# A change to a kernel

A Trainium2 kernel in raw Bass. Each change is traced through the code before it is run; then its result is given, and at the end why.

## The inputs

From the reference program:

~~~python
kernel_name = 'mk_xattn_ffn_d1_seqx_r4_2a1544'
~~~

The reference program's inputs, by name, type and shape:

~~~text
x: float32 [16, 100, 512]
ctx_2048: float32 [16, 361, 512]
L0_xattn_Wq: float32 [512, 512]
L0_xattn_bq: float32 [512]
L0_xattn_Wkv: float32 [512, 1024]
L0_xattn_bkv: float32 [1024]
L0_xattn_Wp: float32 [512, 512]
L0_xattn_bp: float32 [512]
L0_ffn_w13: float32 [2816, 512]
L0_ffn_w2: float32 [512, 1408]
L0_ffn_norm_w: float32 [1408]
~~~

## The kernel

This version passes the check below. Parts that the changes do not touch are left out, as marked.

~~~python
from contextlib import ExitStack
import numpy as np
# ... lines 3 to 9 stand in the diff
P = 128
TOK, C, KEYS, H, HD = 1600, 512, 5776, 16, 32
FF = 1408
NK = C // P
NF = FF // P
NT = -(-TOK // P)
LAST = TOK - (NT - 1) * P
FULL = NT - 1
NU = -(-KEYS // P)
ULAST = KEYS - (NU - 1) * P
KP = NU * P
GH = 4
NG = H // GH
GC = GH * HD
PAIRT = 2 * FULL + 1
NA = H // 2 * PAIRT
PHASE = GH // 2 * PAIRT
PARTS = 3
# ... lines 28 to 33 stand in the diff
CW = [min(CHUNK, KEYS - c) for c in range(0, KEYS, CHUNK)]
NC_ = len(CW)
ODD_HEAD_AT, EVEN_HEAD_AT = [1, 3, 5, 6, 8], [13, 14, 16, 18, 20]
OUT_AT = 11
# ... lines 38 to 44 stand in the diff
DEEP = 4
W2_SPLIT = [(0, 4), (4, 8), (8, NF)]
RING = 4
MAGIC = 12582912.0
LN255 = float(np.log(255.0))
EPS = 1e-5
F16_UNIT = float(2.0 ** 24)
# ... lines 52 to 58 left out
STEP_OF_UNIT = plan_units()
# ... lines 60 to 67 left out
class Chain:
    def __init__(self, eng, sem):
        self.eng, self.sem, self.n = eng, sem, 0
    def mark(self, ins):
        self.n += 1
        ins.then_inc(self.sem, 1)
    def sync(self):
        self.eng.wait_ge(self.sem, self.n)
    def link(self, ins):
        self.mark(ins)
        self.sync()
def build(nc, x, ctxt, ctxl, Wq, bq, Wkv, bkv, Wp, bp, w13T, w2T, norm_w, eye, Qd, Kd, Vd, Od, out):
    ctx = ExitStack()
    with ctx:
        def sb(name, shape, dt):
            return ctx.enter_context(nc.sbuf_tensor(name, shape, dt))
# ... lines 84 to 107 stand in the diff
            return scope.enter_context(nc.sbuf_tensor(name, [P] + shape, dt))[:]
# ... lines 109 to 118 stand in the diff
        for r in (1, 0, 2):
            KT[r] = tmp(f"KT{r}", [KEYS], BF16)
        QT = ring("QT", 3, [NT * P], BF16)
        with ExitStack() as early:
            WQ = tmp("WQ", [NK, C], F32, early)
            XT = ring("XT", 2, [C], F32, early)
            XN = ring("XN", 2, [C], F32, early)
            XNT = ring("XNT", 2, [NK, P], F32, early)
            QF = tmp("QF", [H, HD], F32, early)
            QG = tmp("QG", [H, HD], F32, early)
            QS = ring("QS", 2, [H, P], BF16, early)
            BQ = tmp("BQ", [C], F32, early)
        S = ring("S", 2, [KP], F32)
# ... lines 132 to 138 stand in the diff
        stage.close()
        stage = ExitStack()
        ctx.enter_context(stage)
        WP = tmp("WP", [NK, C], F32, stage)
# ... lines 143 to 146 left out
        W13 = tmp("W13", [NK, WPARTS, 2 * FF], F32R, stage)
        W2 = tmp("W2", [NF, WPARTS, C], F32R, stage)
        XIF = tmp("XIF", [NK, P], F32R, stage)
# ... lines 150 to 156 stand in the diff
        Y = tmp("Y", [C], F32, stage)
        XI = ring("XI", 2, [C], BF16, stage)
        XIT = tmp("XIT", [NK, P], BF16, stage)
        TG = tmp("TG", [FF], F32, stage)
        G = tmp("G", [FF], F32, stage)
        IQ = tmp("IQ", [FF], BF16, stage)
        IQT = tmp("IQT", [NF, P], BF16, stage)
        YO = ring("YO", 2, [C], F32, stage)
# ... lines 165 to 172 stand in the diff
        M = {n: sem(n) for n in names}
        s_ct = [sem(f"s_ct{r}") for r in range(RING)]
        s_kt = [sem(f"s_kt{r}") for r in range(3)]
        s_qt = [sem(f"s_qt{r}") for r in range(3)]
        s_tr = [sem(f"s_tr{r}") for r in range(2)]
        s_vq = [sem(f"s_vq{r}") for r in range(3)]
        block = ctx.enter_context(nc.Block())
        x_v = x
        wkv_v = Wkv.rearrange("(k p) c -> p k c", p=P)
        def unit_rows(u):
            return ULAST if u == NU - 1 else P
        def unit_bank(g, u):
            if g == 0 or STEP_OF_UNIT[g, u] < 0:
                return (PO if u % 2 else PK)[:, 0:2 * GC]
            half = g * NU + u - first_of_step(g, u)
            return PK[:, half * 2 * GC:(half + 1) * 2 * GC]
# ... lines 189 to 193 left out
        def last_of_step(g, u):
            a, b = UNITS[STEP_OF_UNIT[g, u]][-1]
            return a * NU + b
        def stored_v(kb):
            return (kb - NBT) // 2 + 1
# ... lines 199 to 207 stand in the diff
                k = g * NU + u
                n = unit_rows(u)
                if k >= RING:
                    sp.wait_ge(M["s_ku"], k - RING + 1)
# ... lines 212 to 224 stand in the diff
                    sp.dma_start(Kd[g, KEYS - ULAST:KEYS], KS[0:ULAST, full]).then_inc(M["s_kl"], 16)
# ... lines 226 to 245 stand in the diff
                    sp.wait_ge(M["s_xn"], t - 1)
                if t < FULL:
# ... lines 248 to 252 left out
            def load_head(h, piece):
# ... lines 254 to 264 left out
                sp.dma_start_transpose(KT[h % 3][:, c0:c0 + w].rearrange("p (a n) -> p a n", a=1),
                                       Kd[h // GH, c0:c0 + w, h % GH, :]).then_inc(s_kt[h % 3], 16)
            load_x(0)
            load_wg(0)
            for u in range(RING):
                load_unit(0, u)
            sp.dma_start(ident[:, :], eye).then_inc(M["s_w"], 16)
# ... lines 272 to 277 stand in the diff
                if t + 3 < NT:
# ... lines 279 to 282 left out
                if t == NT - 1:
                    load_wg(1)
                    for u in UNITS[-1]:
# ... lines 286 to 295 stand in the diff
                sp.dma_start(Od[:, 2 * HD * p:2 * HD * (p + 1)].rearrange("(t p) c -> p t c", p=P),
                             AO[p % 2]).then_inc(M[f"s_ao{p % 2}"], 16)
            def load_w13(k, e):
                cols = slice(e * 2 * FF // WSP, (e + 1) * 2 * FF // WSP)
                sp.dma_start(W13F[:, k, cols], w13T[k * P:(k + 1) * P, cols]).then_inc(M[f"f_w{k % 2}"], 16)
# ... lines 301 to 306 stand in the diff
            for i in range(NA):
                p, j = divmod(i, PAIRT)
                for g, u in UNITS.get(i + 3, []):
                    if u == 0:
                        load_wg(g)
# ... lines 312 to 321 stand in the diff
                    k = i - WP_AT
                    sp.dma_start(WP[:, k, :], Wp[k * P:(k + 1) * P, :]).then_inc(M["f_c"], 16)
                if i == WP_AT:
                    sp.dma_start(BP, bp.partition_broadcast(P)).then_inc(M["f_c"], 16)
# ... lines 326 to 329 left out
                    load_head(2 * p + 1, ODD_HEAD_AT.index(j))
# ... lines 331 to 340 stand in the diff
                for e in range(WSP):
                    load_w13(k, e)
            sp.wait_ge(M["s_pv"], NA)
# ... lines 344 to 388 left out
        def _(pe):
            def unit(g, u, slices=range(NK)):
                k = g * NU + u
                n = unit_rows(u)
                if 0 in slices:
                    pe.wait_ge(s_ct[k % RING], 16 * (k // RING + 1))
                    if u == 0:
                        pe.wait_ge(M["s_wg"], 16 * (g + 1))
                        pe.wait_ge(M["s_wg1"], 16 * (g + 1))
# ... lines 398 to 408 stand in the diff
            def x_transpose(t):
                pe.wait_ge(M["s_xn"], t + 1)
                if t:
                    pe.wait_ge(M["s_tpe"], t)
                for c in range(NK):
                    last = pe.transpose(PS[0][:, c * P:(c + 1) * P], XN[t % 2][:, c * P:(c + 1) * P], ident[:, :])
                last.then_inc(M["s_tp"], 1)
            x_transpose(0)
            for t in range(NT):
# ... lines 418 to 420 left out
                for c in range(NK):
                    last = pe.matmul(PS[1][:, 0:C], XNT[t % 2][:, c, :], WQ[:, c, :],
# ... lines 423 to 430 left out
            def scores(i, c):
# ... lines 432 to 439 left out
                for f in range(0, CW[c], 512):
                    w = min(512, CW[c] - f)
                    for h, q0, r, p0 in segs:
                        last = pe.matmul(PS[n % 2][p0:p0 + r, f:f + w], QT[h % 3][0:PARTS * HD, q0:q0 + r],
                                         KT[h % 3][0:PARTS * HD, c * CHUNK + f:c * CHUNK + f + w],
                                         start=True, stop=True)
                last.then_inc(M["s_qk"], 1)
            def values(i, part):
                _, segs = tile_of(i)
                g = i // PHASE
                h = segs[0][0] % GH
                w = HD * len(segs)
# ... lines 452 to 460 stand in the diff
                                     VI[g % 2][:, u, h * HD:h * HD + w], start=(u == 0), stop=(u == NU - 1))
                last.then_inc(M["s_pv"] if part == NPV - 1 else M["s_pvp"], 1)
# ... lines 463 to 472 left out
            def transposes(t):
# ... lines 474 to 478 left out
                for c in range(NK):
                    last = pe.transpose(PO[:, c * P:c * P + n], OL[t % 2][0:n, c * P:(c + 1) * P], ident[0:n, 0:n])
                last.then_inc(M["f_tp"], 1)
            def expand(t, half):
# ... lines 483 to 487 left out
                for f in range(0, FF, 512):
                    w = min(512, FF - f)
                    for c in range(NK):
                        if t == 0 and half == 0 and f == 0:
                            pe.wait_ge(M["f_lo"], c + 1)
                        for a in range(WPARTS):
                            last = pe.matmul(PS[half][0:n, f:f + w], XIF[:, c, 0:n],
# ... lines 495 to 501 stand in the diff
                if s < NT:
# ... lines 503 to 508 left out
                    for c in range(NK):
                        last = pe.matmul(PK[0:n, :], OT[:, c, 0:n], WP[:, c, :], start=(c == 0), stop=(c == NK - 1))
# ... lines 511 to 515 left out
                if 0 <= s - 3:
# ... lines 517 to 524 left out
                    for k in range(NF):
                        for a in range(WPARTS):
                            last = pe.matmul(PK[0:n, :], IQF[:, k, 0:n], W2[:, k, a, :],
# ... lines 528 to 534 left out
        def _(act):
            def unit_out(g, u):
                k = g * NU + u
                n = unit_rows(u)
                kb = g * NBT + u // NB
# ... lines 540 to 556 stand in the diff
                act.activation(sd[:, t % 2, 0:1], mv[:, t % 2, 1:2], ACT.Sqrt).then_inc(M["s_act"], 1)
            def x_transposed(t):
                act.wait_ge(M["s_tp"], t + 1)
                if t >= 2:
                    act.wait_ge(M["s_q"], t - 1)
                act.activation(XNT[t % 2].rearrange("p a b -> p (a b)"), PS[0][:, 0:C], ACT.Copy).then_inc(M["s_tpe"], 1)
# ... lines 563 to 567 left out
            for t in range(NT):
                if t + 2 < NT:
                    x_sqrt(t + 2)
                if t + 1 < NT:
# ... lines 572 to 577 stand in the diff
                j = i % PAIRT
                act.wait_ge(M["s_pv"], i + 1)
# ... lines 580 to 590 left out
            for i in range(NA + LAG - 1):
                if i < NA:
                    act.wait_ge(M["s_mx"], i + 1)
# ... lines 594 to 601 stand in the diff
                    values_out(i - LAG + 1)
            def split_hi(n):
# ... lines 604 to 606 left out
                else:
                    act.wait_ge(M["f_w2"], 16)
                    lo, hi = W2_SPLIT[n - NK]
# ... lines 610 to 643 left out
        @block.vector
# ... lines 645 to 694 stand in the diff
                j = t % 2
                v.wait_ge(M[f"s_x{j}"], 16 * (t // 2 + 1) + (16 if t == FULL else 0))
                link(v.bn_stats(st[:, j, 0:6], XT[j]))
                link(v.bn_aggr(mv[:, j, :], st[:, j, 0:6]))
                v.tensor_scalar(mv[:, j, 1:2], mv[:, j, 1:2], EPS, None, ALU.add).then_inc(M["s_sd"], 1)
# ... lines 700 to 703 left out
                v.tensor_scalar(XN[j], XT[j], mv[:, j, 0:1], sd[:, j, 1:2], ALU.subtract, ALU.mult).then_inc(M["s_xn"], 1)
# ... lines 705 to 709 left out
            for t in range(NT):
# ... lines 711 to 715 left out
                v.wait_ge(M["s_q"], t + 1)
                qf = QF.rearrange("p h d -> p (h d)")
                v.tensor_tensor(qf, PS[1][:, 0:C], BQ, ALU.add).then_inc(M["s_qe"], 1)
                v.wait_ge(M["s_qe"], t + 1)
# ... lines 720 to 726 stand in the diff
                if t >= 2:
                    v.wait_ge(M[f"s_qd{j}"], 16 * (t // 2))
                v.tensor_scalar(QS[j][:, :, 0:PARTS * HD].rearrange("p h (a d) -> p h a d", a=PARTS),
                                QG.unsqueeze(2).to_broadcast([P, H, PARTS, HD]), -MAGIC, None,
                                ALU.add).then_inc(M["s_qs"], 1)
                if t == NBT - 1:
                    finish(batch(0, t))
            for m in range(2):
                sl = slice(m * LAST, (m + 1) * LAST)
# ... lines 736 to 748 stand in the diff
                v.memset(S[a][:, KEYS:KP], PAD_SCORE).then_inc(M["s_pad"], 1)
            for i in range(NA):
# ... lines 751 to 755 left out
                for c in range(NC_):
# ... lines 757 to 764 left out
                    if c == 1:
                        if i in v_step_of:
                            v_step(v_step_of[i])
                        if i % PAIRT == 4 and i > PAIRT:
                            pr = i // PAIRT - 1
# ... lines 770 to 777 stand in the diff
                if n < NK:
                    w, f = W13[:, n:n + 1], W13F[:, n:n + 1]
                else:
                    lo, hi = W2_SPLIT[n - NK]
# ... lines 782 to 857 left out
                    split_lo(NK + s)
# ... lines 859 to 938 stand in the diff
                gp.wait_ge(M["s_rz"], p + 1)
                r = RZ[:, p * PAIRT:(p + 1) * PAIRT]
                for m in range(2):
# ... lines 942 to 949 stand in the diff
                if part == 0:
                    gp.wait_ge(s_tr[i % 2], 16 * (i // 2 + 1))
                if i >= 2:
                    gp.wait_ge(*((M["s_pv"], i - 1) if part == NPV - 1 else (M["s_pvp"], (NPV - 1) * (i - 2) + part + 1)))
                gp.tensor_copy(PT[i % 2][:, 2 * t0:2 * t1, :].rearrange("p (t b) q -> p t b q", b=2),
                               PP[i % 2][:, t0:t1, :].bitcast(U8).rearrange("p t (q b) -> p t b q", b=2)).then_inc(M["s_un"], 1)
            def split_w13(k):
                w = W13[:, k]
                gp.wait_ge(M[f"f_w{k % 2}"], 16 * WSP * (k // 2 + 1))
                gp.tensor_scalar(w[:, 0, :], W13F[:, k, :], 1.0, 0.0, ALU.mult, ALU.add).then_inc(M["f_hi"], 1)
# ... lines 960 to 982 stand in the diff
            for _, work, args in sorted(todo, key=lambda w: w[0]):
                work(*args)
            normalise(H // 2 - 1)
            gp.wait_ge(M["f_c"], 16 * (NK + 1))
# ... lines 987 to 1017 left out
def kernel(x, ctx_2048, L0_xattn_Wq, L0_xattn_bq, L0_xattn_Wkv, L0_xattn_bkv, L0_xattn_Wp, L0_xattn_bp,
# ... lines 1019 to 1023 left out
    arrays = {
# ... lines 1025 to 1027 left out
        "Wq": f(L0_xattn_Wq), "bq": f(L0_xattn_bq), "Wkv": f(L0_xattn_Wkv), "bkv": f(L0_xattn_bkv),
        "Wp": f(L0_xattn_Wp), "bp": f(L0_xattn_bp),
# ... lines 1030 to 1041 stand in the diff
    build(nc, *args, *scratch, out)
    r = run_bass_kernel_spmd(nc, [arrays], core_ids=[0])
    return r.results[0]["out"].reshape(16, TOK // 16, C)
~~~

## The check

Each version is built for the chip and then run in the instruction-level simulator with its race detector on. The run must end, and the outputs must be finite and agree with the reference within bounds. A version can fail by a data race, a semaphore race, a deadlock, NaN or inf, wrong values, a read of memory that it has not written, or a refusal by the build. The simulator fills memory that was never written with NaN and refuses most reads of bytes that still belong to an earlier tile. The race detector takes semaphore waits and drains, with what follows from them, as order. Queue order serves between TensorE's matmuls and transposes, except in the row-tile case below; on another engine it does not order a compute instruction's write after an earlier compute instruction's read, whatever the distance. It also counts as data races, when nothing orders them, two engines on one PSUM bank and 32-partition quadrant, reads included; two matmuls from different row tiles of one tiling mode into one bank and quadrant; and two Pool instructions in which different Q7 cores both read or both write the same 16 partitions, the cores being counted from each operand's start partition. A wait on an engine's compute instruction covers its earlier compute instructions. Most reads of SBUF or PSUM bytes last written under another tensor's name are refused, padding included.

## Change 1, to the kernel above

~~~diff
--- before.py
+++ after.py
@@ -3,7 +3,7 @@
 import concourse.bass as bass
 from concourse import mybir
 F32, BF16, F16 = mybir.dt.float32, mybir.dt.bfloat16, mybir.dt.float16
-U8, U16, F32R = mybir.dt.uint8, mybir.dt.uint16, mybir.dt.float32r
+I8, U8, U16, F32R = mybir.dt.int8, mybir.dt.uint8, mybir.dt.uint16, mybir.dt.float32r
 ALU = mybir.AluOpType
 ACT = mybir.ActivationFunctionType
 X = mybir.AxisListType.X
@@ -28,6 +28,8 @@
 WPARTS = 2
 PV_PART = (0, 12, 24, 36, NU)
 NPV = len(PV_PART) - 1
+VT_LO = (0, 16, 32)
+K_CAST, K_SPLIT, K_STORE = 1, 2, 3
 LAG = 4
 PAD_SCORE = 1.0e30
 CHUNK = 1536
@@ -38,7 +40,6 @@
 NB = 4
 BATCH = [list(range(b, min(b + NB, NU))) for b in range(0, NU, NB)]
 NBT = len(BATCH)
-V_BY_DVE = NBT // 2
 WSP = 4
 WP_AT = (NG - 1) * PHASE + 4
 EARLY_W = {0: WP_AT + NK, 1: NA - PAIRT + 2}
@@ -84,24 +85,24 @@
         def sem(name):
             return ctx.enter_context(nc.semaphore(name))
         ident = sb("ident", [P, P], F32)
-        bkv_b = sb("bkv_b", [P, 2, 2, GC], F32)
+        e0 = sb("e0", [P, P], F32)
+        bk_b = sb("bk_b", [P, 2, GC], F32)
+        BV = sb("BV", [P, NG], F32)
+        SV = sb("SV", [P, NG], F32)
+        VMX = sb("VMX", [P, 2, NBT], F32)
+        VS3 = sb("VS3", [P, 2, 3], F32)
         SQN = sb("SQN", [P, NT, H], F32)
         SQP = sb("SQP", [P, H // 2], F32)
-        SVB = sb("SVB", [P, C], F32)
         ZB = sb("ZB", [P, NA], F32)
         RZ = sb("RZ", [P, NA], F32)
-        VM = sb("VM", [P, GC], F32)
-        VT = sb("VT", [P, GC], F32)
-        VA = sb("VA", [P, GC], F32)
-        VR = sb("VR", [P, GC], F32)
         MN = sb("MN", [P, 2, NC_], F32)
-        MS = sb("MS", [P, 2, NC_], F32)
-        L255 = sb("L255", [P, NC_], F32)
+        MS = sb("MS", [P, 2, 1], F32)
+        MJ = sb("MJ", [P, NC_], F32)
         st = sb("st", [P, 2, 8], F32)
         mv = sb("mv", [P, 2, 2], F32)
         sd = sb("sd", [P, 2, 2], F32)
         am = sb("am", [P, 3, H], F32)
-        kam = sb("kam", [P, 3, NB * GH], F32)
+        kam = sb("kam", [P, 2, 2, NB * GH], F32)
         sc = sb("sc", [P, DEEP, 16], F32)
         stage = ExitStack()
         def tmp(name, shape, dt, scope=stage):
@@ -109,10 +110,14 @@
         def ring(name, n, shape, dt, scope=stage):
             return [tmp(f"{name}{r}", shape, dt, scope) for r in range(n)]
         CT = ring("CT", RING, [NK, P], F32)
-        KVB = ring("KVB", 2, [2, NB, GC], F32)
+        KB = ring("KB", 2, [NB, GH, HD + 1], F32)
+        VS = ring("VS", 2, [NB * P], F32)
+        KI = tmp("KI", [NB, GC], I8)
         KD = tmp("KD", [NB, GC], F32)
+        KE = tmp("KE", [NB, GC], F32)
         KS = tmp("KS", [NB, GH, P], BF16)
-        VQ = ring("VQ", 3, [NB, GC], F32)
+        VQ = ring("VQ", 3, [NB * P], F32)
+        VB = ring("VB", 2, [NB * P], BF16)
         WG = tmp("WG", [NK, 2, GC], F32)
         VI = [tmp("VI0", [NU, GC], BF16)]
         KT = [None] * 3
@@ -132,7 +137,7 @@
         Pr = ring("Pr", 2, [NU // 2, P, 2], U8)
         PP = ring("PP", 2, [NU // 2, P], U16)
         with ExitStack() as early:
-            VF = tmp("VF", [NU, GC], F32, early)
+            VF = tmp("VF", [KP], F32, early)
         PT = ring("PT", 2, [NU, P], U16)
         VI.append(tmp("VI1", [NU, GC], BF16))
         AO = ring("AO", 2, [NT, 2 * HD], F32)
@@ -150,7 +155,7 @@
         IQF = tmp("IQF", [NF, P], F32R, stage)
         WN = tmp("WN", [FF], F32, stage)
         OL = ring("OL", 2, [C], F32, stage)
-        OL2 = SVB[:]
+        OL2 = tmp("OL2", [C], F32, stage)
         OT = tmp("OT", [NK, P], F32, stage)
         XB = tmp("XB", [C], F32, stage)
         X1 = ring("X1", DEEP, [C], F32, stage)
@@ -165,8 +170,8 @@
         PS = [ctx.enter_context(nc.psum_tensor(f"PS{i}", [P, CHUNK], F32)) for i in range(2)]
         PO = ctx.enter_context(nc.psum_tensor("PO", [P, C], F32))
         PK = ctx.enter_context(nc.psum_tensor("PK", [P, C], F32))
-        names = """cst s_x0 s_x1 s_w s_sd s_xn s_tp s_tpe s_q s_qe s_qs s_qd0 s_qd1 s_wg s_wg1 s_bk0 s_bk1 s_ku s_kve s_kb
-                   s_kr s_kq s_kd s_kl s_kp s_vd0 s_vd1 s_vmf s_var s_vr s_vi s_vi0 s_qk s_ev s_mx s_exp s_pad s_pvp s_pv s_pve s_rz
+        names = """cst s_x0 s_x1 s_w s_sd s_xn s_tp s_tpe s_q s_qe s_qs s_qd0 s_qd1 s_wg s_wg1 s_bk0 s_bk1 s_bv s_ku s_kve
+                   s_kr s_kn s_ki s_kc s_k6 s_k8 s_kh s_kd s_kl s_kp s_vd0 s_vd1 s_vr s_vt s_vg s_vi s_wp s_qk s_ev s_mx s_exp s_pad s_pvp s_pv s_pve s_rz
                    s_nrm s_un s_ao0 s_ao1 s_dve s_act s_pool
                    f_ol0 f_ol1 f_ol2 f_ola f_tp f_tpe f_pr f_x1 f_xb f_xba f_sd1 f_sd1d f_xi f_xit
                    f_up0 f_up f_rl f_g f_ss f_sd2 f_sd2d f_gw f_iq f_iqt f_dn f_yo f_out0 f_out1 f_w0 f_w1 f_w2 f_hi f_lo f_c f_wn f_fsc f_xif f_iqf""".split()
@@ -199,9 +204,12 @@
         dve_batches = {}
         for g in range(1, NG):
             for b, us in enumerate(BATCH):
-                dve_batches.setdefault(STEP_OF_UNIT[g, us[-1]] + 3, []).append((g, b))
+                dve_batches.setdefault(STEP_OF_UNIT[g, us[-1]] + 2, []).append((g, b))
         v_step_of = {STEP_OF_UNIT[g, NU - 1] + 4: g for g in range(1, NG)}
-        v_loads = {STEP_OF_UNIT[g, NU - 1] + 4 + b: (g, b) for g in range(1, NG) for b in range(NBT)}
+        v_loads = {}
+        for g in range(1, NG):
+            for b in range(NBT):
+                v_loads.setdefault(STEP_OF_UNIT[g, NU - 1] + 4 + b // 2, []).append((g, b))
         @block.sync
         def _(sp):
             def load_unit(g, u):
@@ -212,13 +220,14 @@
                 sp.dma_start(CT[k % RING][:, :, 0:n], ctxl if u == NU - 1 else ctxt[u]).then_inc(s_ct[k % RING], 16)
             def store_v(g, b):
                 kb, us = g * NBT + b, BATCH[b]
-                sp.wait_ge(M["s_kb"], kb + 1)
-                sp.dma_start(Vd[(g - 1) * NU + us[0]:(g - 1) * NU + us[-1] + 1].rearrange("u p c -> p u c"),
-                             KVB[kb % 2][:, 1, 0:len(us), :]).then_inc(M[f"s_vd{kb % 2}"], 16)
+                sp.wait_ge(M["s_kve"], g * NU + us[-1] + 1)
+                sp.dma_start(Vd[g - 1, :, us[0] * P:(us[-1] + 1) * P],
+                             VS[kb % 2][:, 0:len(us) * P]).then_inc(M[f"s_vd{kb % 2}"], 16)
             def store_k(g, b):
                 kb, us = g * NBT + b, BATCH[b]
                 full = len(us) - (us[-1] == NU - 1)
                 sp.wait_ge(M["s_kp"], kb + 1)
+                sp.wait_ge(M["s_kh"], kb + 1)
                 sp.dma_start(Kd[g, us[0] * P:(us[0] + full) * P].rearrange("(n p) h c -> p n (h c)", p=P),
                              KS[:, 0:full].rearrange("p n h c -> p n (h c)")).then_inc(M["s_kd"], 16)
                 if full < len(us):
@@ -226,20 +235,23 @@
             def load_wg(g):
                 if g:
                     sp.wait_ge(M["s_ku"], g * NU)
-                if g >= 2:
-                    sp.wait_ge(M["s_kb"], NBT * (g - 1))
-                for w in range(2):
-                    sp.dma_start(bkv_b[:, g % 2, w, :], bkv[w * C + g * GC:w * C + (g + 1) * GC]
-                                 .partition_broadcast(P)).then_inc(M[f"s_bk{g % 2}"], 16)
+                sp.dma_start(bk_b[:, g % 2, :], bkv[g * GC:(g + 1) * GC].partition_broadcast(P)).then_inc(M[f"s_bk{g % 2}"], 16)
                 sp.dma_start(WG[:, :, 0, :], wkv_v[:, :, g * GC:(g + 1) * GC]).then_inc(M["s_wg"], 16)
                 sp.dma_start(WG[:, :, 1, :], wkv_v[:, :, C + g * GC:C + (g + 1) * GC]).then_inc(M["s_wg1"], 16)
             def load_v(g, b):
                 kb, us = g * NBT + b, BATCH[b]
                 sp.wait_ge(M[f"s_vd{kb % 2}"], 16 * stored_v(kb))
                 if kb >= NBT + 3:
-                    sp.wait_ge(M["s_vi"], kb - 2 - V_BY_DVE)
-                sp.dma_start(VQ[kb % 3][:, 0:len(us), :],
-                             Vd[(g - 1) * NU + us[0]:(g - 1) * NU + us[-1] + 1].rearrange("u p c -> p u c")).then_inc(s_vq[kb % 3], 16)
+                    sp.wait_ge(M["s_vg"], kb - NBT - 2)
+                sp.dma_start(VQ[kb % 3][:, 0:len(us) * P],
+                             Vd[g - 1, :, us[0] * P:(us[-1] + 1) * P]).then_inc(s_vq[kb % 3], 16)
+            def turn_v(g, b):
+                kb, us = g * NBT + b, BATCH[b]
+                sp.wait_ge(M["s_vg"], kb - NBT + 1)
+                if b == 0 and g >= 2:
+                    sp.wait_ge(M["s_pv"], PHASE * (g - 1))
+                sp.dma_start_transpose(VI[g % 2][:, us[0]:us[-1] + 1, :],
+                                       VB[kb % 2][:, 0:len(us) * P]).then_inc(M["s_vi"], 16)
             def load_x(t):
                 s = M[f"s_x{t % 2}"]
                 if t >= 2:
@@ -272,6 +284,8 @@
             load_x(1)
             sp.dma_start(WQ, Wq.rearrange("(k p) c -> p k c", p=P)).then_inc(M["s_w"], 16)
             sp.dma_start(BQ, bq.partition_broadcast(P)).then_inc(M["s_w"], 16)
+            for g in range(NG):
+                sp.dma_start(BV[:, g:g + 1], bkv[C + g * GC:C + (g + 1) * GC].rearrange("(p a) -> p a", a=1)).then_inc(M["s_bv"], 16)
             load_x(2)
             nxt = RING
             for t in range(NT):
@@ -286,10 +300,12 @@
                         load_unit(*u)
                     for piece in range(1, NC_):
                         load_head(0, piece)
-                if 1 <= t <= NBT:
-                    store_k(0, t - 1)
+                if 3 <= t:
+                    store_k(0, t - 3)
                 sp.wait_ge(M["s_qs"], t + 1)
                 sp.dma_start(Qd[t * P:(t + 1) * P], QS[t % 2]).then_inc(M[f"s_qd{t % 2}"], 16)
+            for b in range(NT - 3, NBT):
+                store_k(0, b)
             load_head(0, NC_)
             def store_out(p):
                 sp.wait_ge(M["s_nrm"], p + 1)
@@ -301,6 +317,11 @@
             sp.wait_ge(M["s_qd0"], 16 * (-(-NT // 2)))
             sp.wait_ge(M["s_qd1"], 16 * (NT // 2))
             load_head(0, 0)
+            for n, lo in enumerate(VT_LO):
+                sp.wait_ge(M["s_vt"], n + 1)
+                hi = VT_LO[n + 1] if n + 1 < len(VT_LO) else NU
+                sp.dma_start_transpose(VI[0][:, lo:hi, :],
+                                       VI[1][:, lo:hi, :].rearrange("p u c -> p (u c)")).then_inc(M["s_vi"], 16)
             for s in range(3):
                 for g, u in UNITS[s]:
                     load_unit(g, u)
@@ -312,10 +333,10 @@
                     load_unit(g, u)
                 for g, b in dve_batches.get(i, []):
                     store_v(g, b)
-                for g, b in dve_batches.get(i - 2, []):
+                for g, b in dve_batches.get(i - K_STORE, []):
                     store_k(g, b)
-                if i in v_loads:
-                    load_v(*v_loads[i])
+                for g, b in v_loads.get(i, []):
+                    load_v(g, b)
                 if j == OUT_AT and p:
                     store_out(p - 1)
                 if 0 <= i - WP_AT < NK:
@@ -331,10 +352,10 @@
                 if j in EVEN_HEAD_AT and p + 1 < H // 2:
                     load_head(2 * p + 2, EVEN_HEAD_AT.index(j))
                 sp.wait_ge(M["s_exp"], i + 1)
+                for g, b in v_loads.get(i - 1, []):
+                    turn_v(g, b)
                 if i >= 2:
                     sp.wait_ge(M["s_un"], NPV * (i - 1))
-                else:
-                    sp.wait_ge(*((M["s_vi"], NBT - V_BY_DVE) if i else (M["s_vi0"], V_BY_DVE)))
                 sp.dma_start_transpose(PP[i % 2], Pr[i % 2].rearrange("p t q b -> p (t q b)").bitcast(U16)).then_inc(s_tr[i % 2], 16)
             sp.wait_ge(M["s_qk"], NC_ * NA)
             for k in range(len(EARLY_W), NK):
@@ -398,11 +419,21 @@
                     done = first_of_step(g, u) if g and STEP_OF_UNIT[g, u] >= 0 else k - 1
                     if done > 0:
                         pe.wait_ge(M["s_kve"], done)
+                bank = unit_bank(g, u)
                 for c in slices:
-                    last = pe.matmul(unit_bank(g, u)[0:n, 0:2 * GC], CT[k % RING][:, c, 0:n], WG[:, c, :, :],
-                                     start=(c == 0), stop=(c == NK - 1))
+                    for d in range(2 * (c % 2), 2 * (c % 2) + 2):
+                        if c < 2:
+                            pe.matmul(bank[0:n, 0:GC], CT[k % RING][:, d, 0:n], WG[:, d, 0, :], start=(d == 0), stop=False)
+                        else:
+                            last = pe.matmul(bank[:, GC:GC + n], WG[:, d, 1, :], CT[k % RING][:, d, 0:n],
+                                             start=(d == 0), stop=(d == NK - 1))
+                    if c == 1:
+                        if u == 0:
+                            pe.wait_ge(M[f"s_bk{g % 2}"], 16 * (g // 2 + 1))
+                        pe.matmul(bank[0:n, 0:GC], e0[:, 0:n], bk_b[:, g % 2, :], start=False, stop=True)
                 if NK - 1 in slices:
                     last.then_inc(M["s_ku"], 1)
+            pe.wait_ge(M["cst"], 1)
             for u in BATCH[0]:
                 unit(0, u)
             pe.wait_ge(M["s_w"], 16 * 3)
@@ -452,9 +483,7 @@
                 pe.wait_ge(M["s_un"], NPV * i + part + 1)
                 if part == 0:
                     if i % PHASE == 0:
-                        pe.wait_ge(M["s_vi"], NBT * (g + 1) - V_BY_DVE)
-                        if g == 0:
-                            pe.wait_ge(M["s_vi0"], V_BY_DVE)
+                        pe.wait_ge(M["s_vi"], 16 * (len(VT_LO) + NBT * g))
                     pe.wait_ge(*((M["s_pve"], i) if i else (M["s_kve"], NU + NB)))
                 for u in range(*PV_PART[part:part + 2]):
                     last = pe.matmul(PO[:, 0:w], PT[i % 2][:, u, :].bitcast(F16),
@@ -495,7 +524,7 @@
                                              W13[:, c, a, half * FF + f:half * FF + f + w],
                                              start=(c == 0 and a == 0), stop=(c == NK - 1 and a == WPARTS - 1))
                 last.then_inc(M["f_up" if half else "f_up0"], 1)
-            pe.wait_ge(M["f_c"], 16 * (NK + 1))
+            pe.wait_ge(M["s_wp"], NK)
             pe.wait_ge(M["s_ev"], NC_ * NA)
             transposes(0)
             for s in range(NT + 3):
@@ -540,17 +569,35 @@
                 act.wait_ge(M["s_ku"], last_of_step(g, u) + 1 if g and STEP_OF_UNIT[g, u] >= 0 else k + 1)
                 if u % NB == 0:
                     if kb >= 2:
-                        act.wait_ge(M["s_kq"], kb - 1)
+                        act.wait_ge(M["s_kr"], kb - 1)
                     if kb >= NBT + 2:
                         act.wait_ge(M[f"s_vd{kb % 2}"], 16 * stored_v(kb - 2))
-                if u == NU - 1:
-                    act.wait_ge(M["s_vmf"], 2 * g + 1)
-                if g == 0:
-                    act.activation(KVB[kb % 2][0:n, 0, u % NB, :], unit_bank(g, u)[0:n, 0:GC], ACT.Copy)
-                    act.activation(VF[0:n, u, :], unit_bank(g, u)[0:n, GC:2 * GC], ACT.Copy).then_inc(M["s_kve"], 1)
-                    return
-                act.activation(KVB[kb % 2][0:n, :, u % NB, :], unit_bank(g, u)[0:n, 0:2 * GC].rearrange("p (a c) -> p a c", a=2),
-                               ACT.Copy).then_inc(M["s_kve"], 1)
+                if k == 0:
+                    act.wait_ge(M["s_bv"], 16 * NG)
+                bank = unit_bank(g, u)
+                act.activation(KB[kb % 2][0:n, u % NB, :, 0:HD], bank[0:n, 0:GC].rearrange("p (h d) -> p h d", d=HD), ACT.Copy)
+                v_to = VS[kb % 2][:, u % NB * P:u % NB * P + n] if g else VF[:, u * P:u * P + n]
+                act.activation(v_to, bank[:, GC:GC + n], ACT.Identity, bias=BV[:, g:g + 1]).then_inc(M["s_kve"], 1)
+            def k_round(g, b):
+                kb, n = g * NBT + b, len(BATCH[b])
+                act.wait_ge(M["s_kn"], kb + 1)
+                act.activation(KI[:, 0:n, :].rearrange("p n (h d) -> p n h d", d=HD), KB[kb % 2][:, 0:n, :, 0:HD],
+                               ACT.Copy, scale=127.0).then_inc(M["s_ki"], 1)
+                act.wait_ge(M["s_ki"], kb + 1)
+                if kb:
+                    act.wait_ge(M["s_kp"], kb)
+                act.activation(KE[:, 0:n, :], KI[:, 0:n, :], ACT.Copy).then_inc(M["s_kc"], 1)
+            def k_high(g, b):
+                kb, n = g * NBT + b, len(BATCH[b])
+                if kb:
+                    act.wait_ge(M["s_kd"], 16 * kb)
+                if b == 0 and g:
+                    act.wait_ge(M["s_kl"], 16 * g)
+                for a, (full, done) in enumerate(((KD, "s_k6"), (KE, "s_k8"))):
+                    act.wait_ge(M[done], kb + 1)
+                    top = full[:, 0:n, :].bitcast(BF16).rearrange("p n (h d w) -> p n h d w", d=HD, w=2)[:, :, :, :, 1]
+                    last = act.activation(KS[:, 0:n, :, a * HD:(a + 1) * HD], top, ACT.Copy)
+                last.then_inc(M["s_kh"], 1)
             act.wait_ge(M["cst"], 1)
             def x_sqrt(t):
                 act.wait_ge(M["s_sd"], t + 1)
@@ -572,6 +619,10 @@
                     x_transposed(t + 1)
                 for u in (BATCH[t + 1] if t + 1 < NBT else []):
                     unit_out(0, u)
+                if 1 <= t <= NBT:
+                    k_high(0, t - 1)
+                if t < NBT:
+                    k_round(0, t)
             act.wait_ge(M["s_pad"], 2)
             def values_out(i):
                 p, segs = tile_of(i)
@@ -594,8 +645,12 @@
                     if i >= 2:
                         act.wait_ge(s_tr[i % 2], 16 * (i // 2))
                     act.activation(Pr[i % 2].rearrange("p t q b -> p t b q"),
-                                   S[i % 2].rearrange("p (t b q) -> p t b q", b=2, q=P), ACT.Exp, bias=MS[:, i % 2, NC_ - 1:NC_],
+                                   S[i % 2].rearrange("p (t b q) -> p t b q", b=2, q=P), ACT.Exp, bias=MS[:, i % 2, 0:1],
                                    scale=-1.0, accum_out=ZB[:, i:i + 1]).then_inc(M["s_exp"], 1)
+                for g, b in dve_batches.get(i - K_SPLIT, []):
+                    k_high(g, b)
+                for g, b in dve_batches.get(i - K_CAST, []):
+                    k_round(g, b)
                 for u in UNITS.get(i + 1, []):
                     unit_out(*u)
                 if i >= LAG - 1:
@@ -645,50 +700,43 @@
         def _(v):
             chain = Chain(v, M["s_dve"])
             link = chain.link
-            v.memset(L255[:, 0:NC_ - 1], 0.0)
-            v.memset(L255[:, NC_ - 1:NC_], LN255)
+            v.memset(e0[:, :], 0.0).then_inc(chain.sem, 1)
+            chain.n += 1
+            chain.sync()
+            v.memset(e0[0:1, :], 1.0)
             for a in range(2):
                 link(v.memset(AO[a], 0.0))
                 link(v.memset(QS[a], 0.0))
-                link(v.memset(KVB[a], 0.0))
-            link(v.memset(VF[:, NU - 1, :], 0.0))
+                link(v.memset(KB[a], 127.0e-8))
+                link(v.memset(VS[a], 0.0))
+            link(v.memset(VF[:, (NU - 1) * P:KP], 0.0))
             v.memset(KS, 0.0).then_inc(M["cst"], 1)
             v.wait_ge(M["cst"], 1)
             def batch(g, b):
                 kb = g * NBT + b
-                n = len(BATCH[b])
                 us = BATCH[b]
-                B_ = KVB[kb % 2]
-                vals = VF[:, us[0]:us[-1] + 1, :] if g == 0 else B_[:, 1, 0:n, :]
-                v.wait_ge(M["s_kb"], kb + 1)
-                if b == 0 and g:
-                    v.wait_ge(M["s_var"], g)
-                chain.mark(v.tensor_reduce((VM if b == 0 else VT)[:, :], vals.rearrange("p n c -> p c n"), X, ALU.max,
-                                           apply_absolute_value=True))
-                if kb >= 1:
-                    v.wait_ge(M["s_kq"], kb)
-                chain.mark(v.tensor_reduce(kam[:, 0, 0:n * GH], B_[:, 0, 0:n, :].rearrange("p n (h d) -> p n h d", d=HD),
+                n = len(us)
+                w = (n - 1) * P + unit_rows(us[-1])
+                K_ = kam[:, kb % 2]
+                v.wait_ge(M["s_kve"], g * NU + us[-1] + 1)
+                if kb >= 2:
+                    v.wait_ge(M["s_k6"], kb - 1)
+                chain.mark(v.tensor_reduce(K_[:, 0, 0:n * GH], KB[kb % 2][:, 0:n].rearrange("p n h d -> p (n h) d"),
                                            X, ALU.max, apply_absolute_value=True))
                 yield
-                chain.sync()
-                if b:
-                    ins = v.tensor_tensor(VM[:, :], VM[:, :], VT[:, :], ALU.max)
-                    ins.then_inc(M["s_vmf"], 1) if b == NBT - 1 else chain.mark(ins)
-                chain.mark(v.tensor_scalar(kam[:, 1, 0:n * GH], kam[:, 0, 0:n * GH], 1.0 / 127.0, 1e-8, ALU.mult, ALU.max))
+                vals = VS[kb % 2][:, 0:w] if g else VF[:, us[0] * P:us[0] * P + w]
+                chain.mark(v.tensor_reduce(VMX[:, g % 2, b:b + 1], vals, X, ALU.max, apply_absolute_value=True))
                 yield
                 chain.sync()
-                if b == NBT - 1:
-                    v.wait_ge(M["s_vmf"], 2 * g + 2)
-                v.reciprocal(kam[:, 2, 0:n * GH], kam[:, 1, 0:n * GH]).then_inc(M["s_kr"], 1)
+                v.reciprocal(K_[:, 1, 0:n * GH], K_[:, 0, 0:n * GH]).then_inc(M["s_kr"], 1)
                 yield
                 v.wait_ge(M["s_kr"], kb + 1)
             def v_step(g):
-                v.wait_ge(M["s_var"], g + 1)
-                link(v.tensor_scalar(VT[:, :], VA[:, :], 1.0 / 127.0, 1e-8, ALU.mult, ALU.max))
-                v.tensor_scalar(SVB[:, g * GC:(g + 1) * GC], VT[:, :], F16_UNIT, None, ALU.mult)
-                if g:
-                    v.wait_ge(M["s_vi"], NBT * g - V_BY_DVE)
-                v.reciprocal(VR[:, :], VT[:, :]).then_inc(M["s_vr"], 1)
+                T = VS3[:, g % 2]
+                link(v.tensor_reduce(T[:, 0:1], VMX[:, g % 2, :], X, ALU.max))
+                link(v.tensor_scalar(T[:, 1:2], T[:, 0:1], 1.0 / 127.0, 1e-8, ALU.mult, ALU.max))
+                link(v.tensor_scalar(SV[:, g:g + 1], T[:, 1:2], F16_UNIT, None, ALU.mult))
+                v.reciprocal(T[:, 2:3], T[:, 1:2]).then_inc(M["s_vr"], 1)
                 v.wait_ge(M["s_vr"], g + 1)
             v.wait_ge(M["s_w"], 16 * 3)
             def layernorm(t):
@@ -720,7 +768,7 @@
                 link(v.tensor_scalar(qf, qf, float(1.0 / np.sqrt(np.float32(HD))), None, ALU.mult))
                 link(v.tensor_reduce(am[:, 0, :], QF, X, ALU.max, apply_absolute_value=True))
                 link(v.tensor_scalar(am[:, 1, :], am[:, 0, :], 1.0 / 127.0, 1e-8, ALU.mult, ALU.max))
-                v.tensor_scalar(SQN[:, t, :], am[:, 1, :], -1.0, None, ALU.mult)
+                v.tensor_scalar(SQN[:, t, :], am[:, 1, :], -1.0 / 127.0, None, ALU.mult)
                 link(v.reciprocal(am[:, 2, :], am[:, 1, :]))
                 link(v.tensor_tensor(QG, QF, am[:, 2, :].unsqueeze(2).to_broadcast([P, H, HD]), ALU.mult))
                 link(v.tensor_scalar(QG, QG, MAGIC, None, ALU.add))
@@ -736,13 +784,11 @@
                 last = v.tensor_copy(SQP[sl, :], SQN[sl, FULL, :].rearrange("p (a b) -> p a b", b=2)[:, :, m])
                 link(last)
             v_step(0)
-            for b in range(V_BY_DVE):
-                us = BATCH[b]
-                q = VF[:, us[0]:us[-1] + 1, :]
-                link(v.tensor_tensor(q, q, VR[:, :].unsqueeze(1).to_broadcast([P, len(us), GC]), ALU.mult))
-                link(v.tensor_scalar(q, q, MAGIC, None, ALU.add))
-                v.tensor_scalar(VI[0][:, us[0]:us[-1] + 1, :], q, -MAGIC, None, ALU.add).then_inc(M["s_vi0"], 1)
-            v.wait_ge(M["s_vi0"], V_BY_DVE)
+            for n, lo in enumerate(VT_LO):
+                hi = VT_LO[n + 1] if n + 1 < len(VT_LO) else NU
+                q = VF[:, lo * P:hi * P]
+                link(v.tensor_scalar(q, q, VS3[:, 0, 2:3], MAGIC, ALU.mult, ALU.add))
+                v.tensor_scalar(VI[1][:, lo:hi, :].rearrange("p u c -> p (u c)"), q, -MAGIC, None, ALU.add).then_inc(M["s_vt"], 1)
             v.wait_ge(M["s_qd0"], 16 * (-(-NT // 2)))
             v.wait_ge(M["s_qd1"], 16 * (NT // 2))
             for a in range(2):
@@ -770,8 +816,8 @@
                             v.reciprocal(RZ[:, pr * PAIRT:(pr + 1) * PAIRT],
                                          ZB[:, pr * PAIRT:(pr + 1) * PAIRT]).then_inc(M["s_rz"], 1)
                 v.wait_ge(M["s_ev"], NC_ * (i + 1))
-                v.tensor_tensor_scan(MS[:, i % 2, :], MN[:, i % 2, :], L255[:, :], 3.0e38, ALU.min,
-                                     ALU.add).then_inc(M["s_mx"], 1)
+                v.tensor_scalar(MJ[:, :], MN[:, i % 2, :], LN255, None, ALU.add, ALU.min,
+                                accum_out=MS[:, i % 2, 0:1]).then_inc(M["s_mx"], 1)
             v.wait_ge(M["s_exp"], NA)
             v.reciprocal(RZ[:, NA - PAIRT:NA], ZB[:, NA - PAIRT:NA]).then_inc(M["s_rz"], 1)
             def split_lo(n):
@@ -859,80 +905,48 @@
         @block.gpsimd
         def _(gp):
             link = Chain(gp, M["s_pool"]).link
-            absmax = bass.bass_isa.ReduceOp.absmax
-            def bias(g, b):
-                kb = g * NBT + b
-                n = len(BATCH[b])
-                us = BATCH[b]
-                B_ = KVB[kb % 2]
-                if us[-1] == NU - 1:
-                    gp.wait_ge(M["s_kr"], kb - 1)
-                    if g:
-                        gp.wait_ge(M[f"s_vd{kb % 2}"], 16 * stored_v(kb - 2))
-                    gp.memset(B_[:, :, len(us) - 1, :], 0.0).then_inc(M["s_vmf"], 1)
-                    gp.wait_ge(M["s_vmf"], 2 * g + 1)
-                gp.wait_ge(M["s_kve"], g * NU + us[-1] + 1)
-                if b == 0:
-                    gp.wait_ge(M[f"s_bk{g % 2}"], 32 * (g // 2 + 1))
-                parts = [(slice(0, P), 0, n)]
-                if us[-1] == NU - 1:
-                    parts = [(slice(0, P), 0, n - 1), (slice(0, ULAST), n - 1, n)]
-                for m, (r, lo, hi) in enumerate(parts):
-                    rr = r.stop
-                    for w in range(2):
-                        kv = VF[r, us[0] + lo:us[0] + hi, :] if w and g == 0 else B_[r, w, lo:hi, :]
-                        ins = gp.tensor_tensor(kv, kv,
-                                               bkv_b[r, g % 2, w, :].unsqueeze(1)
-                                               .to_broadcast([rr, hi - lo, GC]), ALU.add)
-                        if m == len(parts) - 1 and w == 1:
-                            ins.then_inc(M["s_kb"], 1)
-                        else:
-                            link(ins)
-                gp.wait_ge(M["s_kb"], kb + 1)
+            def k_scale(g, b):
+                kb, n = g * NBT + b, len(BATCH[b])
+                m = n * GH
+                gp.wait_ge(M["s_kr"], kb + 1)
+                KA = KB[kb % 2][:, 0:n].rearrange("p n h d -> p (n h) d")[:, :, 0:HD]
+                gp.tensor_tensor(KA, KA, kam[:, kb % 2, 1, 0:m].unsqueeze(2).to_broadcast([P, m, HD]),
+                                 ALU.mult).then_inc(M["s_kn"], 1)
             def k_parts(g, b):
-                kb = g * NBT + b
-                n = len(BATCH[b])
-                B_ = KVB[kb % 2]
-                gp.wait_ge(M["s_kr"], kb + 1)
+                kb, n = g * NBT + b, len(BATCH[b])
                 m = n * GH
                 v3 = lambda a: a[:, 0:n, :].rearrange("p n (h d) -> p (n h) d", d=HD)
-                v2 = lambda a: a[:, 0:n, :].rearrange("p n c -> p (n c)")
-                part = lambda a: KS[:, 0:n, :, a * HD:(a + 1) * HD].rearrange("p n h d -> p (n h) d")
-                KA = B_[:, 0]
-                link(gp.tensor_tensor(v3(KA), v3(KA), kam[:, 2, 0:m].unsqueeze(2).to_broadcast([P, m, HD]), ALU.mult))
-                link(gp.tensor_scalar(v2(KA), v2(KA), 1.0, MAGIC, ALU.mult, ALU.add))
-                link(gp.tensor_scalar(v2(KA), v2(KA), 1.0, -MAGIC, ALU.mult, ALU.add))
-                gp.tensor_tensor(v3(KD), v3(KA), kam[:, 1, 0:m].unsqueeze(2).to_broadcast([P, m, HD]),
-                                 ALU.mult).then_inc(M["s_kq"], 1)
-                gp.wait_ge(M["s_kq"], kb + 1)
+                top = lambda a: a[:, 0:n, :].bitcast(BF16).rearrange("p n (h d w) -> p (n h) d w", d=HD, w=2)[:, :, :, 1]
+                gp.wait_ge(M["s_kc"], kb + 1)
+                if kb:
+                    gp.wait_ge(M["s_kh"], kb)
+                gp.tensor_tensor(v3(KD), v3(KE), kam[:, kb % 2, 0, 0:m].unsqueeze(2).to_broadcast([P, m, HD]),
+                                 ALU.mult).then_inc(M["s_k6"], 1)
+                gp.wait_ge(M["s_k6"], kb + 1)
+                gp.tensor_tensor(v3(KE), v3(KD), top(KD), ALU.subtract).then_inc(M["s_k8"], 1)
+                gp.wait_ge(M["s_k8"], kb + 1)
                 if kb:
                     gp.wait_ge(M["s_kd"], 16 * kb)
                 if b == 0 and g:
                     gp.wait_ge(M["s_kl"], 16 * g)
-                link(gp.tensor_scalar(part(0), v3(KD), 1.0, 0.0, ALU.mult, ALU.add))
-                link(gp.tensor_tensor(v3(KD), v3(KD), part(0), ALU.subtract))
-                link(gp.tensor_scalar(part(1), v3(KD), 1.0, 0.0, ALU.mult, ALU.add))
-                gp.tensor_tensor(part(2), v3(KD), part(1), ALU.subtract).then_inc(M["s_kp"], 1)
-                gp.wait_ge(M["s_kp"], kb + 1)
-            def v_max(g):
-                gp.wait_ge(M["s_vmf"], 2 * g + 2)
-                gp.partition_all_reduce(VA[:, :], VM[:, :], P, absmax).then_inc(M["s_var"], 1)
+                gp.tensor_tensor(KS[:, 0:n, :, 2 * HD:3 * HD].rearrange("p n h d -> p (n h) d"), v3(KE), top(KE),
+                                 ALU.subtract).then_inc(M["s_kp"], 1)
             def v_quant(g, b):
+                k = g * NBT + b
                 us = BATCH[b]
-                k = g * NBT + b
-                n = len(us)
-                q = VQ[k % 3][:, 0:n, :] if g else VF[:, us[0]:us[-1] + 1, :]
-                if b == 0 or g == 0:
+                w = (len(us) - 1) * P + unit_rows(us[-1])
+                q = VQ[k % 3][:, 0:w]
+                if b == 0:
                     gp.wait_ge(M["s_vr"], g + 1)
-                    if g >= 2:
-                        gp.wait_ge(M["s_pv"], PHASE * (g - 1))
-                if g:
-                    gp.wait_ge(s_vq[k % 3], 16 * ((k - NBT) // 3 + 1))
-                link(gp.tensor_tensor(q, q, VR[:, :].unsqueeze(1).to_broadcast([P, n, GC]), ALU.mult))
-                link(gp.tensor_scalar(q, q, 1.0, MAGIC, ALU.mult, ALU.add))
-                gp.tensor_scalar(VI[g % 2][:, us[0]:us[-1] + 1, :], q, 1.0, -MAGIC, ALU.mult,
-                                 ALU.add).then_inc(M["s_vi"], 1)
-                gp.wait_ge(M["s_vi"], k + 1 - V_BY_DVE)
+                gp.wait_ge(s_vq[k % 3], 16 * ((k - NBT) // 3 + 1))
+                link(gp.tensor_scalar(q, q, VS3[:, g % 2, 2:3], MAGIC, ALU.mult, ALU.add))
+                if k >= NBT + 2:
+                    gp.wait_ge(M["s_vi"], 16 * (len(VT_LO) + k - NBT - 1))
+                gp.tensor_scalar(VB[k % 2][:, 0:w], q, 1.0, -MAGIC, ALU.mult, ALU.add).then_inc(M["s_vg"], 1)
+            def scale_wp(k):
+                gp.wait_ge(M["f_c"], 16 * (NK + 1))
+                gp.wait_ge(M["s_vr"], NG)
+                gp.tensor_scalar(WP[:, k, :], WP[:, k, :], SV[:, k:k + 1], 1.0, ALU.mult, ALU.mult).then_inc(M["s_wp"], 1)
             def normalise(p):
                 a = AO[p % 2]
                 gp.wait_ge(M["s_pve"], PAIRT * (p + 1))
@@ -942,8 +956,7 @@
                     w = a[:, 0:FULL, m * HD:(m + 1) * HD]
                     link(gp.tensor_tensor(w, w, r[:, m * FULL:(m + 1) * FULL].unsqueeze(2).to_broadcast([P, FULL, HD]), ALU.mult))
                 w = a[:, FULL, :]
-                link(gp.tensor_tensor(w, w, r[:, 2 * FULL:2 * FULL + 1].to_broadcast([P, 2 * HD]), ALU.mult))
-                gp.tensor_tensor(a, a, SVB[:, 2 * HD * p:2 * HD * (p + 1)].unsqueeze(1).to_broadcast([P, NT, 2 * HD]),
+                gp.tensor_tensor(w, w, r[:, 2 * FULL:2 * FULL + 1].to_broadcast([P, 2 * HD]),
                                  ALU.mult).then_inc(M["s_nrm"], 1)
             def unpack(i, part):
                 t0, t1 = PV_PART[part] // 2, PV_PART[part + 1] // 2
@@ -960,23 +973,21 @@
                 gp.wait_ge(M["f_hi"], k + 1)
                 gp.tensor_tensor(w[:, 1, :], W13F[:, k, :], w[:, 0, :].bitcast(F32), ALU.subtract).then_inc(M["f_lo"], 1)
             gp.wait_ge(M["cst"], 1)
-            gp.wait_ge(M["s_w"], 16 * 3)
-            bias(0, 0)
-            for b in range(NBT):
-                if b + 1 < NBT:
-                    bias(0, b + 1)
-                elif b == NBT - 1:
-                    v_max(0)
-                k_parts(0, b)
-            for b in range(V_BY_DVE, NBT):
-                v_quant(0, b)
+            for b in range(NBT + 1):
+                if b < NBT:
+                    k_scale(0, b)
+                if b:
+                    k_parts(0, b - 1)
+            for a in range(2):
+                link(gp.memset(VB[a], 0.0))
             todo = []
             for g in range(1, NG):
                 end = STEP_OF_UNIT[g, NU - 1]
                 for b, us in enumerate(BATCH):
-                    todo += [(STEP_OF_UNIT[g, us[-1]] + 1, bias, (g, b)), (STEP_OF_UNIT[g, us[-1]] + 3.5, k_parts, (g, b)),
-                             (end + 5 + b, v_quant, (g, b))]
-                todo.append((end + 3, v_max, (g,)))
+                    step = STEP_OF_UNIT[g, us[-1]] + 2
+                    todo += [(step + 1, k_scale, (g, b)), (step + 2, k_parts, (g, b)),
+                             (end + 4.95 + b // 2, v_quant, (g, b))]
+            todo += [(WP_AT + 6 + k, scale_wp, (k,)) for k in range(NK)]
             todo += [(i + 2.3 + 0.2 * part, unpack, (i, part)) for i in range(NA) for part in range(NPV)]
             todo += [(PAIRT * (p + 1) + LAG + 1, normalise, (p,)) for p in range(H // 2 - 1)]
             todo += [(step + WSP + 1, split_w13, (k,)) for k, step in EARLY_W.items()]
@@ -1030,12 +1041,12 @@
         "w13T": f(f(L0_ffn_w13).T), "w2T": f(f(L0_ffn_w2).T), "norm_w": f(L0_ffn_norm_w),
         "eye": np.eye(P, dtype=np.float32),
     }
-    nc = bacc.Bacc("TRN2", target_bir_lowering=False, num_devices=1)
+    nc = bacc.Bacc("TRN2", target_bir_lowering=False, num_devices=1, dynamic_dma_scratch_size=2048)
     args = [nc.dram_tensor(n, arrays[n].shape, F32, kind="ExternalInput").ap() for n in _INS]
     scratch = [
         nc.dram_tensor("q_rows", (NT * P, H, P), BF16, kind="Internal").ap(),
         nc.dram_tensor("k_rows", (NG, KEYS, GH, P), BF16, kind="Internal").ap(),
-        nc.dram_tensor("v_rows", ((NG - 1) * NU, P, GC), F32, kind="Internal").ap(),
+        nc.dram_tensor("v_rows", (NG - 1, P, KP), F32, kind="Internal").ap(),
         nc.dram_tensor("attn_out", (NT * P, C), F32, kind="Internal").ap(),
     ]
     out = nc.dram_tensor("out", (TOK, C), F32, kind="ExternalOutput").ap()
~~~

### Trace

1. Hunks in order.
- Constants: I8, VT_LO, K_CAST/K_SPLIT/K_STORE; V_BY_DVE goes.
- SBUF: `e0`, `bk_b`, `BV`, `SV`, `VMX`, `VS3`, `KB`, `VS`, `KI`, `KE`, `VB`, `MJ` added; `KVB`, `SVB`, VM/VT/VA/VR go; `VF` becomes `[KP]`; `OL2` gets its own tile.
- Semaphores: s_bv, s_kn, s_ki, s_kc, s_k6, s_k8, s_kh, s_vt, s_vg, s_wp; `s_vi` is now raised by DMA.
- SP: stores moved, `turn_v` and the VT_LO transposes added.
- PE: K bias by matmul, V computed transposed. ACT: `k_round`, `k_high`. DVE: new `batch`, `v_step`, VF quantisation, `accum_out` minimum. Pool: `k_scale`, `k_parts`, `v_quant`, `scale_wp`.
- Host: DMA scratch 2048, `v_rows` reshaped.

2. Space. Old: bkv_b 2048, SVB 2048, four V tiles 2048, KVB 8192, together 14336. New: e0 512, bk_b 1024, KB 4224, VS 4096, KI 512, KE 2048, VB 2048, together 14464 plus small columns. Growth is slight and the scratch shrinks.

3. Overlay. VF is 5888*4 = 23552 bytes, and PT is 2*46*128*2 = 23552, so PT covers VF exactly and VI1 starts after it. Staging in VI[1] while VF is read does not collide. PT is first written after exp(0), which follows `s_mx` from DVE, behind all VF reads.

4. PSUM groups in `unit`. c=0 gives d=0,1 and c=1 gives d=2,3 plus the `e0` bias for K; c=2,3 give the same d for V. Does V's `start=(d == 0)` clear K's bits too early? The Trainium skill's PSUM page says a first matmul clears the bits of the whole bank, not the data; K has stopped by then. The bias multiplies row 0 only, since `e0[0:1, :]` is 1; PE waits on `cst`, raised by a later DVE instruction. `s_bk` is 16*(g//2+1), one DMA per load. Sound.

5. K reuse, middle trip kb=5. ACT's unit_out(5) waits `s_kr` >= 4, so batch 3 was reduced. Who protects KB[1] from Pool and ACT? k_round(3) stands earlier on ACT, waited `s_kn` and then waits `s_ki`, so KB readers are finished. KE: k_round(5) waits `s_kp` 5 for Pool; ACT's own k_high(4) read precedes the `s_ki` increment that ACT waits on. KI: k_high(4) waited `s_k6`, which stands behind `s_kc`. The last batch has n=2 with 16 rows in unit 45; older rows of KB are finite and are not stored.

6. K stores in the prologue. t=3..12 stores b=0..9, then 10 and 11. k_high(b) at ACT trip b+1 needs store b-1 at SP trip b+2, which needs `s_qs` b+2. DVE trip b+1 needs x_transposed(b+1) from ACT trip b, and x_sqrt(b+3), which heads ACT trip b+1 before k_high. No cycle shows. At t=12 `load_head` pieces 1 to 3 come with b=0..8 stored, 36 units = 4608 keys = three chunks; the wait inside load_head is left out.

7. Main-loop order. Pool runs k_scale at key+1 and k_parts at key+2; ACT k_round at key+1 and k_high at key+2; SP stores at key+3. For keys one apart, k_high needs the previous store at SP trip key+2, at its beginning, before that trip's `s_exp` wait. The units' places on PE are left out; the printed waits show no cycle.

8. V scales. `VMX` is chained before `s_kr`; `v_step` links its stages; `SV` is written before the reciprocal that raises `s_vr`; `scale_wp` waits `s_vr` NG and all of `f_c`; PE waits `s_wp` NK. BV is waited at 64, the total of its four DMAs. MS: exp(i-2) precedes the reuse; MJ: DVE's own wait on `s_ev` covers its previous write. Closed.

9. `s_vi` counting. It starts with three transposes, 48, and PE waits for the total. For g=1, NBT=12: v_loads puts b=0 and b=1 on one step, so SP's next trip issues turn_v of kb=12 and kb=13 back to back. turn_v(13) waits only `s_vg` >= 2. Does anything make kb=12's transpose complete before kb=13 is issued? v_quant(13) has k < NBT+2, so it does not wait on `s_vi`; nothing does.

10. v_quant(14) reuses VB[0] and waits `s_vi` >= 16*(3+14-12-1) = 64, meant as "turn 12 has landed". At that time turns 12 and 13 may both be in flight and both raise `s_vi`. The Trainium skill's DMA page says a semaphore counts up to 16 engines that finish independently, that completion is not FIFO per issuing engine, and that two DMAs in flight on one semaphore can fill each other's count; 48+8+8 meets 64 with turn 12 unfinished. VB[0] would be overwritten while it is read.

11. Does a later wait repair it? v_quant(15) waits 80, with turn 14 allowed in flight after `s_vg` 3, so the mixing recurs. Other DMA streams printed here with several in flight use split semaphores (s_vd0/1, s_qd0/1, s_ct per slot) or wait for a total; `s_kd` has one store in flight, since k_parts waits the previous one. `s_vi` is the exception.

12. Could transitive order close it? Pool between v_quant(13) and v_quant(14) runs unpack, which waits `s_tr` of other transposes on the same queue. By the DMA page completion is not FIFO per issuing engine, so a later DMA's full count need not show that an earlier one has landed. It stays open.

13. Forecast: the other changes hold on the printed lines. The intermediate wait on `s_vi` with two transposes in flight can be met by either's increments and is expected to be reported as a semaphore race. The remaining doubt is whether the detector treats transposes of one queue as ordered.

Verdict before the run: it fails with a semaphore race (chance of passing: 36 in 100).

### Result

The version failed with a semaphore race.

~~~text
SemaphoreRace: Pool (I-25702) waits for semaphore $135 s_vi >= 64, which can be met by SP (I-585) (incremented it to 64) and also by SP (I-587) (incremented it to 80): on hardware the wait may pass after either.
~~~

## Trying a fix

Step 10 found it: Pool's wait for 64 on `s_vi` is `v_quant(14)`, and SP's I-585 and I-587, reaching 64 and 80, are turns 12 and 13. Each VB slot needs its own count; splitting keeps both transposes in flight. PE waits for both totals.

~~~diff
--- before.py
+++ after.py
@@ -172,5 +172,5 @@
         PK = ctx.enter_context(nc.psum_tensor("PK", [P, C], F32))
         names = """cst s_x0 s_x1 s_w s_sd s_xn s_tp s_tpe s_q s_qe s_qs s_qd0 s_qd1 s_wg s_wg1 s_bk0 s_bk1 s_bv s_ku s_kve
-                   s_kr s_kn s_ki s_kc s_k6 s_k8 s_kh s_kd s_kl s_kp s_vd0 s_vd1 s_vr s_vt s_vg s_vi s_wp s_qk s_ev s_mx s_exp s_pad s_pvp s_pv s_pve s_rz
+                   s_kr s_kn s_ki s_kc s_k6 s_k8 s_kh s_kd s_kl s_kp s_vd0 s_vd1 s_vr s_vt s_vg s_vi s_vi0 s_vi1 s_wp s_qk s_ev s_mx s_exp s_pad s_pvp s_pv s_pve s_rz
                    s_nrm s_un s_ao0 s_ao1 s_dve s_act s_pool
                    f_ol0 f_ol1 f_ol2 f_ola f_tp f_tpe f_pr f_x1 f_xb f_xba f_sd1 f_sd1d f_xi f_xit
@@ -252,5 +252,5 @@
                     sp.wait_ge(M["s_pv"], PHASE * (g - 1))
                 sp.dma_start_transpose(VI[g % 2][:, us[0]:us[-1] + 1, :],
-                                       VB[kb % 2][:, 0:len(us) * P]).then_inc(M["s_vi"], 16)
+                                       VB[kb % 2][:, 0:len(us) * P]).then_inc(M[f"s_vi{kb % 2}"], 16)
             def load_x(t):
                 s = M[f"s_x{t % 2}"]
@@ -484,5 +484,9 @@
                 if part == 0:
                     if i % PHASE == 0:
-                        pe.wait_ge(M["s_vi"], 16 * (len(VT_LO) + NBT * g))
+                        if g == 0:
+                            pe.wait_ge(M["s_vi"], 16 * len(VT_LO))
+                        else:
+                            pe.wait_ge(M["s_vi0"], 16 * (NBT // 2) * g)
+                            pe.wait_ge(M["s_vi1"], 16 * (NBT // 2) * g)
                     pe.wait_ge(*((M["s_pve"], i) if i else (M["s_kve"], NU + NB)))
                 for u in range(*PV_PART[part:part + 2]):
@@ -942,5 +946,5 @@
                 link(gp.tensor_scalar(q, q, VS3[:, g % 2, 2:3], MAGIC, ALU.mult, ALU.add))
                 if k >= NBT + 2:
-                    gp.wait_ge(M["s_vi"], 16 * (len(VT_LO) + k - NBT - 1))
+                    gp.wait_ge(M[f"s_vi{k % 2}"], 16 * ((k - NBT) // 2))
                 gp.tensor_scalar(VB[k % 2][:, 0:w], q, 1.0, -MAGIC, ALU.mult, ALU.add).then_inc(M["s_vg"], 1)
             def scale_wp(k):
~~~

Turn k needs `s_vg` from `v_quant(k)`, which now waits for turn k-2 on the same semaphore, so one slot never has two increments in flight. NBT is 12, so each group adds six turns per slot and PE's totals are 96*g. Two semaphores are added and no SBUF. The remaining risk is a second fault hidden behind this one, in the left-out lines or in the new K path. Chance of passing: 77 in 100.

The patched version passed the check.

The pass confirms that one semaphore per VB slot removes the race, and that the new totals of 96*g per slot and the two added semaphores hold; it was not run on a chip. The hidden second fault that the forecast allowed for did not appear. The patch cures the fault: `v_quant` still waits for the same turn, k-2, turns 12 and 13 may still overlap, and no part of the change is given up.

## Why change 1 failed

The rule is the message's, and the Trainium skill's DMA page agrees: a count shows that a DMA's data has landed only where no increment that the wait does not count can stand in for one of that DMA's; here turn 13's could stand in for turn 12's. By that page a chip is exposed (not run). In the kernel before the change no DMA raised `s_vi`: Pool's own compute instructions did, and a wait on an engine's compute instruction covers its earlier compute instructions, so an intermediate value was exact.

The trace in hindsight. The forecast of the trace was right. Steps 9 and 10 decided it and hold. The result settles the doubts of steps 12 and 13: neither the other transposes on the queue nor queue order makes the wait safe for the checker. The reason that step 12 gives does not fit the case: by the sort keys, the unpacks between `v_quant(13)` and `v_quant(14)` wait for a `PP` transpose that SP issues two trips before turn 12. It is an earlier DMA, not a later one, so its count cannot show that turn 12 has landed. Steps 6 and 7 left the wait inside `load_head` and the units' places on PE to unseen lines; the patched version keeps those parts, and it passed, so no cycle arose in the simulator.

To carry over. When a buffer-reuse wait moves from a compute engine's increments to DMA completions, list the DMAs that can be in flight at each intermediate wait value. If one that the wait does not count is ordered neither after the wait nor after the increments that the wait counts, it is a race, even from one queue.
